# A change to a kernel

A Trainium2 kernel in raw Bass. Each change is traced through the code before it is run; then its result is given, and at the end why.

## The inputs

From the reference program:

~~~python
kernel_name = 'mk_seq_postln_d2_jaxref_r8_107ed4'
~~~

The reference program's inputs, by name, type and shape:

~~~text
L0_attn_x: float32 [16, 256, 128]
L0_attn_W_qkv: float32 [128, 384]
L0_attn_b_qkv: float32 [384]
L0_attn_W_proj: float32 [128, 128]
L0_attn_b_proj: float32 [128]
L0_ffn_q_nw: float32 [255, 128]
L0_ffn_q_nb: float32 [255]
L0_ffn_q_w1: float32 [256, 128, 16]
L0_ffn_q_b1: float32 [256, 16]
L0_ffn_q_w2: float32 [256, 16, 128]
L0_ffn_q_b2: float32 [256, 128]
L0_ffn_k_nw: float32 [255, 128]
L0_ffn_k_nb: float32 [255]
L0_ffn_k_w1: float32 [256, 128, 16]
L0_ffn_k_b1: float32 [256, 16]
L0_ffn_k_w2: float32 [256, 16, 128]
L0_ffn_k_b2: float32 [256, 128]
L0_ffn_v_nw: float32 [255, 128]
L0_ffn_v_nb: float32 [255]
L0_ffn_v_w1: float32 [256, 128, 16]
L0_ffn_v_b1: float32 [256, 16]
L0_ffn_v_w2: float32 [256, 16, 128]
L0_ffn_v_b2: float32 [256, 128]
L0_ffn_f_nw: float32 [255, 128]
L0_ffn_f_nb: float32 [255]
L0_ffn_f_w1: float32 [256, 128, 16]
L0_ffn_f_b1: float32 [256, 16]
L0_ffn_f_w2: float32 [256, 16, 128]
L0_ffn_f_b2: float32 [256, 128]
L1_attn_Wg: float32 [128, 128]
L1_attn_bg: float32 [128]
L1_attn_Wv: float32 [128, 128]
L1_attn_bv: float32 [128]
L1_attn_Wd: float32 [128, 128]
L1_attn_bd: float32 [128]
L1_ffn_Wqkv: float32 [6, 128, 3072]
L1_ffn_q_scale: float32 [6, 64]
L1_ffn_k_scale: float32 [6, 64]
L1_ffn_Wo: float32 [6, 1024, 128]
L1_ffn_ln_g: float32 [6, 128]
L1_ffn_ln_b: float32 [6, 128]
L1_ffn_W1: float32 [6, 128, 682]
L1_ffn_b1: float32 [6, 682]
L1_ffn_W2: float32 [6, 341, 128]
L1_ffn_b2: float32 [6, 128]
~~~

## The kernel

This version passes the check below. Parts that the changes do not touch are left out, as marked.

~~~python
from contextlib import ExitStack
import numpy as np
import concourse.bass as bass
from concourse import mybir
F32 = mybir.dt.float32
BF16 = mybir.dt.bfloat16
F32R = mybir.dt.float32r
U32 = mybir.dt.uint32
I32 = mybir.dt.int32
ALU = mybir.AluOpType
ACT = mybir.ActivationFunctionType
AX_X = mybir.AxisListType.X
SEQS = 16
T = 256
D = 128
# ... lines 16 to 23 left out
A_HEADS = 16
# ... lines 25 to 33 left out
def causal_attention(nc, dram, X, rows_dram, ident):
    with ExitStack() as ctx:
        def sb(name, shape, dt=F32):
            return ctx.enter_context(nc.sbuf_tensor("a_" + name, shape, dt))
# ... lines 38 to 57 left out
        V = sb("V", [128, 2, 2, A_HEADS, 32])
# ... lines 59 to 73 left out
        banks = [ctx.enter_context(nc.psum_tensor(f"a_bank{i}", [128, 512], F32)) for i in range(8)]
# ... lines 75 to 79 left out
        def wait(eng, name, seq, per=1, part=None):
# ... lines 81 to 101 left out
        def _(sp):
# ... lines 103 to 109 left out
            for rows in rows_dram:
                for part in range(4):
                    sp.dma_start(rows.rearrange("(q p n) c -> q p (n c)", q=4, p=128)[part], zeros[:]).then_inc(s["rows_cleared"], 16)
            sp.wait_ge(s["rows_cleared"], 16 * 4 * len(rows_dram))
        @block.tensor
        def _(pe):
# ... lines 116 to 139 left out
            def score_banks(pair, mask, left, right, rows, j, left_late, right_late, par, done):
                gs = range(4) if j == 0 else range(2 * j - 2, 2 * j)
                width = 512 // len(gs)
                masked = slice(0, 128) if j == 0 or mask is mask_k else slice(128, 256)
# ... lines 144 to 148 left out
                for n, g in enumerate(gs):
                    for job, i in pair:
                        at = slice(64 * (i % 2), 64 * (i % 2) + rows)
                        mm = nc.tensor.matmul(banks[job % 4][:, width * n:width * n + width], left[at, par, 2 * g + i // 2, left_late],
                                              right[at, par, 2 * g + i // 2, right_late], start=False, stop=n == len(gs) - 1,
                                              skip_group_check=True)
                        if n == len(gs) - 1:
                            mm.then_inc(s[done], 1)
            def scores(k, par, job):
# ... lines 158 to 169 left out
                if j == 0:
                    score_banks(pair, mask_q, qs, ks, A_ROWS, j, slice(0, 128), slice(0, 128), par, "s_done")
                else:
                    score_banks(pair, mask_q, qs, ks, A_ROWS, j, slice(128, 256), slice(0, 256), par, "s_done")
            def scores_turned(p, was, job):
# ... lines 175 to 184 left out
                if j == 0:
                    score_banks(pair, mask_k, ks, qs, A_AUG, j, slice(128, 256), slice(128, 256), was, "st_done")
                else:
                    score_banks(pair, mask_k, ks, qs, A_AUG, j, slice(0, 128), slice(0, 256), was, "st_done")
            def attend(t, par, G):
# ... lines 190 to 197 left out
                bank, at = banks[6 + G // 2], 256 * (G % 2)
                for tile in range(2):
                    for i in range(4):
                        rhs = PTa[:, par, i, G, :] if tile == 0 else PTb[:, par, i, G, :]
                        mm = nc.tensor.matmul(bank[32 * i:32 * i + 32, at + 128 * tile:at + 256], V[:, par, tile, 4 * G + i, :], rhs,
                                              start=tile == 0, stop=tile == 1, skip_group_check=True)
                mm.then_inc(s["pv_done"], 1)
            def values_turned(t, gp):
# ... lines 206 to 208 left out
                for tile in range(2):
                    for g in range(2):
                        at = 256 * tile + 128 * g
                        mm = nc.tensor.transpose(banks[6 + gp][:, at:at + 128], raw[:, gp, 256 * g + 128 * tile:256 * g + 128 * tile + 128],
# ... lines 213 to 289 left out
        def _(act):
            act.wait_ge(s["bias_done"], 1)
            act.wait_ge(s["memset_done"], 5)
            def first_piece(k, job):
# ... lines 294 to 297 left out
                for g in range(2):
                    G = 2 * (job % 4) + g
# ... lines 300 to 302 left out
            def second_piece(k, job):
# ... lines 304 to 310 left out
                nc.scalar.activation(second[:, job % 2, :], rest[:, job % 2, :], ACT.Copy, scale=later[:, job // 4, 1:2])\
# ... lines 312 to 322 left out
            def take_values(t, gp):
# ... lines 324 to 327 left out
                nc.scalar.activation(raw[:, gp, :], banks[6 + gp][:], ACT.Copy).then_inc(s["raw_ready"], 1)
            def take_turned_back(t):
# ... lines 330 to 333 left out
                nc.scalar.activation(yT[:], banks[6][:, 0:T], ACT.Copy).then_inc(s["yt_ready"], 1)
# ... lines 335 to 361 left out
        def _(pool):
            nc.gpsimd.memset(eps[:], 1e-5).then_inc(s["memset_done"], 1)
            nc.gpsimd.memset(mean_w[:], 1.0 / 128).then_inc(s["memset_done"], 1)
            nc.gpsimd.memset(V[:], 0.0).then_inc(s["memset_done"], 1)
            pool.wait_ge(s["memset_done"], 3)
            nc.gpsimd.memset(V[:, :, :, :, A_DH:A_DH + 1], 1.0).then_inc(s["memset_done"], 1)
# ... lines 368 to 395 left out
        def _(dve):
# ... lines 397 to 400 left out
            def rest_of(k, job):
# ... lines 402 to 408 left out
                for g in range(2):
                    G = 2 * (job % 4) + g
                    cols = slice(256 * g, 256 * g + 256)
# ... lines 412 to 414 left out
            def values(k, par):
# ... lines 416 to 419 left out
                nc.vector.tensor_tensor(V[:, par, :, :, 0:A_DH], banks[4][:, 0:256].rearrange("p (t h d) -> p t h d", t=2, d=A_DH),
# ... lines 421 to 451 left out
            def normalised(t, gp):
                if not live(t):
                    return
                wait(dve, "turned_done", t, 2, gp + 1)
                if gp == 0:
                    wait(dve, "back_done", t - 1)
                turned = banks[6 + gp][:].rearrange("p (t h c) -> p t h c", t=2, c=32)
                nc.vector.reciprocal(rden[:, gp], turned[:, :, :, A_DH]).then_inc(s["rden_ready"], 1)
                wait(dve, "rden_ready", t, 2, gp + 1)
                nc.vector.tensor_tensor(y[:, :, 8 * gp:8 * gp + 8, :], turned[:, :, :, 0:A_DH],
                                        rden[:, gp].unsqueeze(3).to_broadcast([128, 2, 8, A_DH]), ALU.mult).then_inc(s["y_ready"], 1)
# ... lines 463 to 496 left out
            def slot(k, par):
# ... lines 498 to 508 left out
                normalised(t, 0)
                rest_of(k, 6)
                rest_of(k, 7)
                normalised(t, 1)
# ... lines 513 to 556 left out
CHUNKS = 32
CHUNK_LEAVES = LEAVES // CHUNKS
SLOTS = 64
SG = 4
SGROUPS = SLOTS // SG
NT = SEQS * T // 128
PIECES = 3
BROWS = CHUNK_LEAVES * (PIECES + 1)
ROW = D + BROWS // 2
SRING = 2
# ... lines 567 to 573 left out
def standardise(nc, dram, X, XN, ident):
    with ExitStack() as ctx:
        def sb(name, shape, dt=F32):
            return ctx.enter_context(nc.sbuf_tensor("n_" + name, shape, dt))
# ... lines 578 to 585 left out
        ps = ctx.enter_context(nc.psum_tensor("n_ps", [128, 2, 512], F32))
# ... lines 587 to 666 left out
def routed_feed_forwards(nc, dram, src, modules, act_func, rows_dram, out_dram, scattered, gathered, bias_dram, table, pos):
    with ExitStack() as ctx:
        n_mod = len(modules)
        tag = modules[0][0]
        def sb(name, shape, dt=F32):
            return ctx.enter_context(nc.sbuf_tensor(f"{tag}_{name}", shape, dt))
# ... lines 673 to 716 left out
        rows = sb("rows", [128, NT, ROW])
# ... lines 718 to 730 left out
        py = ctx.enter_context(nc.psum_tensor(f"{tag}_ps_y", [128, 512], F32))
# ... lines 732 to 741 left out
        def leaf_rows(m):
            first = CHUNK_LEAVES * PIECES
            return slice(32 * m, 32 * m + first), slice(32 * m + first, 32 * m + 32)
# ... lines 745 to 759 left out
        def _(sp):
# ... lines 761 to 769 left out
            def load_weights(m):
                name, _, half = modules[m]
                quarter = CHUNKS // 4
                for part in range(4):
                    at = CHUNKS * half + quarter * part
                    sp.dma_start(table[:, at:at + quarter, :], dram[name + "_w"][:, quarter * part:quarter * part + quarter, :])\
# ... lines 776 to 811 left out
        def _(pe):
            pe.wait_ge(s["consts_in"], 16 * len(consts))
            pe.wait_ge(s["memset_done"], 5)
            def build_rows(k):
                if k >= 2:
                    pe.wait_ge(s["rows_ready"], k - 1)
                for t in range(4):
                    at = 512 * k + 128 * t
                    mm = nc.tensor.transpose(ph[:, k % 2, 128 * t:128 * t + 128], src[:, at:at + 128], ident[:])
# ... lines 821 to 854 left out
            def turn(q, u):
                r, at = u // 2 % SRING, SG * (u % 2)
# ... lines 857 to 861 left out
                for j in range(SG):
                    nc.tensor.transpose(px[:, 128 * j:128 * j + 128], xrow[:, r, at + j, 0:D], ident[:])
                for j in range(SG):
                    mm = nc.tensor.matmul(pl[0:BROWS, 128 * j:128 * j + 128], xrow[:, r, at + j, D:ROW].bitcast(BF16), ident_b[:],
                                          start=True, stop=True)
                mm.then_inc(s["xt_done"], 1)
            def hidden(q, u):
# ... lines 869 to 874 left out
                for j in range(SG):
                    cols = slice(128 * j, 128 * j + 128)
                    nc.tensor.matmul(ph[:, u % 2, cols], W1[:, u % 2, j, :], xT[:, u % 2, cols], start=j == 0, stop=False,
                                     skip_group_check=True)
                for j in range(SG):
                    cols = slice(128 * j, 128 * j + 128)
# ... lines 881 to 883 left out
            def second(q, u, packed):
# ... lines 885 to 887 left out
                for j in range(SG):
                    cols = slice(128 * j, 128 * j + 128)
                    w = table[:, bass.ds(field(packed, j), 1), 128:256].rearrange("p o n -> p (o n)")
                    nc.tensor.matmul(py[:, cols], hm[:, u % 2, cols], w, start=j == 0, stop=False, skip_group_check=True)
                for j in range(SG):
                    cols = slice(128 * j, 128 * j + 128)
# ... lines 894 to 924 left out
        def _(act):
            w = CHUNKS + BROWS
            def rows_taken(k):
                act.wait_ge(s["rows_done"], k + 1)
                nc.scalar.activation(rows[:, 4 * k:4 * k + 4, 0:D], ph[:, k % 2, :].rearrange("p (t d) -> p t d", d=D), ACT.Copy)\
                    .then_inc(s["rows_ready"], 1)
            def token_onehots(m, g):
# ... lines 932 to 936 left out
                nc.scalar.activation(oc[:, :, 4 * g:4 * g + 4].rearrange("p c t -> p t c"), tiles[:, :, 0:CHUNKS], ACT.Copy)\
                    .then_inc(s["oc_ready"], 1)
                nc.scalar.activation(mod8[:, 4 * g:4 * g + 4, :], tiles[:, :, CHUNKS:], ACT.Copy).then_inc(s["oc_ready"], 1)
            def turned(q, u):
# ... lines 941 to 943 left out
                nc.scalar.activation(xT[:, u % 2, :], px[:], ACT.Copy).then_inc(s["xt_ready"], 1)
                if not isinstance(q, int) or q >= 4:
                    act.wait_ge(s["out_done"], q - 3)
                nc.scalar.activation(ohT[:, u, :], pl[0:BROWS, :], ACT.Copy).then_inc(s["oh_ready"], 1)
# ... lines 948 to 952 left out
            def outputs(q, u):
                act.wait_ge(s["out_done"], q + 1)
                k, odd = u // 2, u % 2
                if odd == 0 and (not isinstance(q, int) or q >= 4):
                    quad = q // UNROLL if isinstance(q, int) else (q - u) // UNROLL
                    act.wait_ge(s[f"y_out{k}"], 16 * quad)
                nc.scalar.activation(yrow[:, k, 512 * odd:512 * odd + 512], py[:], ACT.Copy).then_inc(s["y_ready"], 1)
# ... lines 960 to 964 left out
            def step(q, u):
                if live(q):
                    turned(q, u)
# ... lines 968 to 973 left out
        def _(pool):
# ... lines 975 to 995 left out
            def scatter(m):
# ... lines 997 to 1001 left out
                nc.gpsimd.tensor_copy(rows[:, :, D:ROW].bitcast(BF16), mod8[:]).then_inc(s["mod_ready"], 1)
                pool.wait_ge(s["mod_ready"], m + 2)
                pool.wait_ge(s["pos_ready"], m + 2)
                for t in range(NT):
                    nc.gpsimd.indirect_dma_start(rows_dram[m], bass.IndirectOffsetOnAxis(ap=pos[:, m, t:t + 1], axis=0),
                                                 rows[:, t, :], None).then_inc(scattered[m], 16)
# ... lines 1008 to 1024 left out
        def _(dve):
# ... lines 1026 to 1046 left out
            def positions(m):
                for h in range(2):
                    dve.wait_ge(s["cnt_done"], 2 * m + h + 1)
                    half = slice(16 * h, 16 * h + 16)
# ... lines 1051 to 1138 left out
def leaf_attention(nc, dram, XN, Q, K, V, v_dram, pos, v_arrived):
    with ExitStack() as ctx:
        def sb(name, shape, dt=F32):
            return ctx.enter_context(nc.sbuf_tensor("t_" + name, shape, dt))
# ... lines 1143 to 1164 left out
        def _(pool):
            gather_rows(nc, V, v_dram, pos, 2, v_arrived)
# ... lines 1167 to 1169 left out
        def _(pe):
            pe.wait_ge(s["ident_in"], 16)
            def turned(k):
                if k >= 2:
                    pe.wait_ge(s["qk_ready"], k - 1)
                for n, rows in enumerate((Q, K)):
                    for t in range(2):
                        at = 256 * n + 128 * t
                        mm = nc.tensor.transpose(ps_qk[:, k % 2, at:at + 128], rows[:, 2 * k + t, :], ident[:])
# ... lines 1179 to 1188 left out
            def weights_turned(k):
# ... lines 1190 to 1192 left out
                for tq in range(2):
                    for tk in range(2):
                        at = T * tk + 128 * tq
                        mm = nc.tensor.transpose(ps_t[:, k % 2, at:at + 128], Pn[:, k % 2, tq, 128 * tk:128 * tk + 128], ident[:])
                mm.then_inc(s["pt_done"], 1)
            def attend(k):
# ... lines 1199 to 1202 left out
                for t in range(2):
                    mm = nc.tensor.matmul(ps_o[:, k % 2, 0:T], V[:, 2 * k + t, :], PT[:, k % 2, t, :], start=t == 0, stop=t == 1)
                mm.then_inc(s["o_done"], 1)
            for i in range(SEQS + 3):
                if i < SEQS:
                    turned(i)
# ... lines 1209 to 1215 left out
        def _(act):
            def turned(k):
# ... lines 1218 to 1220 left out
                nc.scalar.activation(QK[:, k % 2, :], ps_qk[:, k % 2, :], ACT.Copy).then_inc(s["qk_ready"], 1)
# ... lines 1222 to 1228 left out
            def weights_turned(k):
# ... lines 1230 to 1232 left out
                nc.scalar.activation(PT[:, k % 2].rearrange("p a t -> p (a t)"), ps_t[:, k % 2, :], ACT.Copy).then_inc(s["pt_ready"], 1)
            for i in range(SEQS + 2):
                if i < SEQS:
                    turned(i)
# ... lines 1237 to 1241 left out
        def _(dve):
# ... lines 1243 to 1250 left out
            def normalised(k):
                dve.wait_ge(s["p_ready"], 2 * k + 2)
                nc.vector.reciprocal(rden[:, k % 2], den[:, k % 2]).then_inc(s["rden_ready"], 1)
                dve.wait_ge(s["rden_ready"], k + 1)
                if k >= 2:
                    dve.wait_ge(s["pt_done"], k - 1)
                for t in range(2):
                    nc.vector.tensor_scalar(Pn[:, k % 2, t, :], P[:, k % 2, t, :], rden[:, k % 2, t:t + 1], None, ALU.mult)\
                        .then_inc(s["pn_ready"], 1)
# ... lines 1260 to 1263 left out
            for i in range(SEQS + 3):
                if 1 <= i < SEQS + 1:
                    maxima(i - 1)
                if 1 <= i < SEQS + 1:
                    normalised(i - 1)
                if i >= 3:
                    residual(i - 3)
def add_and_norm(nc, dram, X, Y, tag, ident, leaf=None, out=None, s_out=None):
    with ExitStack() as ctx:
        def sb(name, shape, dt=F32):
            return ctx.enter_context(nc.sbuf_tensor(f"{tag}_{name}", shape, dt))
# ... lines 1275 to 1281 left out
        ps = ctx.enter_context(nc.psum_tensor(f"{tag}_ps", [128, 2, 512], F32))
        ps_var = ctx.enter_context(nc.psum_tensor(f"{tag}_var", [128, 2, 512], F32))
        ps_rstd = ctx.enter_context(nc.psum_tensor(f"{tag}_spread", [128, 2, 512], F32))
        names = "memset_done turned presum r_ready mean_done xc_ready xsq_ready var_done std_ready rstd_ready spread_done x_ready".split()
# ... lines 1286 to 1303 left out
        def _(pe):
            pe.wait_ge(s["memset_done"], 2)
            def turned(b):
# ... lines 1307 to 1311 left out
                mm.then_inc(s["turned"], 1)
# ... lines 1313 to 1333 left out
            for i in range(NB + 4):
                if leaf is not None and i < NB:
                    turned(i)
# ... lines 1337 to 1376 left out
        def _(dve):
# ... lines 1378 to 1380 left out
            def summed(b):
                dve.wait_ge(s["turned"], b + 1)
# ... lines 1383 to 1413 left out
def fast_feedforward_block(nc, dram, X, rows_dram, out_dram, scattered, gathered, arrived, bias_dram, ident):
    with ExitStack() as ctx:
        XN = ctx.enter_context(nc.sbuf_tensor("b_XN", [128, SEQS * T], F32))
        Q = ctx.enter_context(nc.sbuf_tensor("b_Q", [128, NT, D], F32))[:]
        table = ctx.enter_context(nc.sbuf_tensor("b_table", [128, 2 * CHUNKS, 256], F32))[:]
        pos = ctx.enter_context(nc.sbuf_tensor("b_pos", [128, 3, NT], U32))
        half = CHUNKS // 2
        K = table[:, 0:half, :].rearrange("p c (a d) -> p (c a) d", d=D)
        V = table[:, half:CHUNKS, :].rearrange("p c (a d) -> p (c a) d", d=D)
        standardise(nc, dram, X, XN, ident)
        routed_feed_forwards(nc, dram, XN, [("q", Q, 1), ("k", K, 0), ("v", V, 1)], ACT.Relu, rows_dram, out_dram,
                             scattered[0:3], gathered, bias_dram[0:3], table, pos)
        leaf_attention(nc, dram, XN, Q, K, V, out_dram[2], pos, arrived[0])
# ... lines 1427 to 1473 left out
def gated_scan(nc, dram, X, X0, W_whole, s_w, ident, W, bias):
    with ExitStack() as ctx:
        def sb(name, shape, dt=F32):
            return ctx.enter_context(nc.sbuf_tensor("c_" + name, shape, dt))
# ... lines 1478 to 1488 left out
        ps = ctx.enter_context(nc.psum_tensor("c_gates", [128, GATE_BANKS, 512], F32))
# ... lines 1490 to 1584 left out
        def _(dve):
            def scanned(b):
# ... lines 1587 to 1595 left out
                for half in range(2):
                    cols = slice(T * half, T * half + T)
# ... lines 1598 to 1632 left out
HEADS = 16
DH = 64
WIN = 32
INNER = HEADS * DH
HP = HEADS // 2
# ... lines 1638 to 1640 left out
HEAD_COLS = HP * DH
# ... lines 1642 to 1646 left out
def local_attention_layers(nc, dram, X, XM, W_whole, s_w):
    with ExitStack() as ctx:
        def sb(name, shape, dt=F32):
            return ctx.enter_context(nc.sbuf_tensor(name, shape, dt))
# ... lines 1651 to 1653 left out
        Wo = sb("d_Wo", [128, HP, 128])
        W1a = sb("d_W1a", [128, HID])
        W1g = sb("d_W1g", [128, HID])
        W2 = sb("d_W2", [128, HCH, 128])
        vecs_n = sb("d_vecs_n", [128, 2])
        vecs_g = sb("d_vecs_g", [128, HCH])
        vecs_a = sb("d_vecs_a", [128, HCH + 1])
        qkscale = sb("d_qkscale", [128, 2, DH])
        rot_const = sb("d_rot_const", [128, 2, 2, 2, DH])
        rot = sb("d_rot", [128, 2, 2, 2, DH])
        mask = sb("d_mask", [128, DH], BF16)
        mask_rows = sb("d_mask_rows", [128, 2, 128], BF16)
        ident = sb("d_ident", [128, 128])
        centre = sb("d_centre", [128, 128])
        eps = sb("d_eps", [128, 1])
        preload = sb("d_preload", [128, 3])
        xs = sb("d_xs", [128, 128])
        xs_large = sb("d_xs_large", [128, 128])
        xs_rest = sb("d_xs_rest", [128, 128])
        xs_high = sb("d_xs_high", [128, 2, 128], F32R)
        xs_low = sb("d_xs_low", [128, 2, 128], F32R)
        sq = sb("d_sq", [128, 2, INNER])
        rs = sb("d_rs", [128, 2, INNER])
        rc = sb("d_rc", [128, 2, 2, INNER])
        ss = sb("d_ss", [128, 2, HEADS])
        length = sb("d_length", [128, 2, HEADS])
        norm = sb("d_norm", [128, 2, HEADS])
        inv = sb("d_inv", [128, 2, 2, HEADS])
        QT = sb("d_QT", [128, HP, 128])
        KT = sb("d_KT", [128, HP, WIN + 256])
        sc = sb("d_sc", [128, 2, HP, DH])
        mx = sb("d_mx", [128, HEADS])
        P = sb("d_P", [128, HP, 2, DH])
        den = sb("d_den", [128, HEADS])
        rden = sb("d_rden", [128, HEADS])
        PT = sb("d_PT", [128, HP, 128])
        V = sb("d_V", [128, 2, 2, HEAD_COLS])
        VW = sb("d_VW", [128, 2, 4, HEAD_COLS])
        OT = sb("d_OT", [128, HP, 128])
        xs2 = sb("d_xs2", [128, 128])
        xsq = sb("d_xsq", [128, 128])
        xsq_sum = sb("d_xsq_sum", [128, 1])
        std = sb("d_std", [128, 1])
        rstd = sb("d_rstd", [128, 1])
        xh = sb("d_xh", [128, 128])
        xn = sb("d_xn", [128, 2, 128])
        G = sb("d_G", [128, HCH, 128])
        H = sb("d_H", [128, HCH, 128])
        pair = [ctx.enter_context(nc.psum_tensor(f"d_pair{i}", [128, 2, 512], F32)) for i in range(4)]
        k_pair, q_pair, v_pair, kt_pair, qt_pair, s_pair, pt_pair, o_pair = (pair[i] for i in (3, 2, 2, 2, 0, 1, 0, 0))
        proj_bank, down_bank, centred_bank = pair[1][:, 0, :], pair[1][:, 0, :], pair[1][:, 1, :]
        gate_bank, up_bank = pair[2][:, 1, :], pair[3][:, 0, :]
        names = """w_in wo_in w1a_in w1g_in w2_in vecs_n_in vecs_g_in vecs_a_in qks_in consts_in memset_done tables
            w_cut w_high w_split xs_ready xs_large xs_rest xs_high xs_split
            q0_done q1_done k0_done k1_done v0_done v1_done rq0_ready rq1_ready rk0_ready rk1_ready sq0_ready sq1_ready sk0_ready sk1_ready
            ssq_ready ssk_ready len_ready norm_ready inv_ready addq_ready addk_ready finq_ready fink_ready
            tq_done tk_done qt_ready kt_ready s_done mx_ready sc_ready p_ready den_ready rden_ready pt_done pt_ready
            v0_ready v1_ready vw_in0 vw_in1 pn_ready pv_done ot_ready proj_done xm_ready xs2_ready
            mean_done xsq_ready std_ready rstd_ready xh_ready xht_done xn_ready upa_done upg_done g_ready h_ready down_done x_ready
            sqrt_loaded gelu_loaded exp_loaded gate_pe gate_pool gate_sp""".split()
        s = {n: ctx.enter_context(nc.semaphore("d_" + n)) for n in names}
        ctx.callback(clear_semaphores, nc, s)
        def wait(eng, name, t, ahead=0, per=1, part=None):
            tile = t.k + ahead
            if isinstance(tile, int) and not 0 <= tile < TILES:
                return
            eng.wait_ge(s[name], tile * per + (per if part is None else part) + (X_READY_AHEAD if name == "x_ready" else 0))
        class Tile:
            def __init__(self, l, b, par, behind):
                shift = (par - behind) // 2
                self.k = l * 32 + b * 2 + par - behind
                self.par = (par - behind) % 2
                self.b, self.l = (b + shift if shift else b), l
                if isinstance(self.b, int) and self.b < 0:
# ... lines 1728 to 1791 left out
        def columns(stream, t, shift=0):
            lo = PAD + 128 * t.par - shift
            return stream[:, t.b, lo:lo + 128]
        def heads(flat):
            return flat.rearrange("p (h d) -> p h d", d=DH)
        def flat_pair(ps):
            return ps[:].rearrange("p a n -> p (a n)")
        block = ctx.enter_context(nc.Block())
        @block.sync
        def _(sp):
            sp.dma_start(ident[:], dram["ident"]).then_inc(s["consts_in"], 16)
            sp.dma_start(rot_const[:], dram["rotary"]).then_inc(s["consts_in"], 16)
            sp.dma_start(mask[:], dram["window_mask"]).then_inc(s["consts_in"], 16)
            sp.dma_start(mask_rows[:], dram["window_rows"]).then_inc(s["consts_in"], 16)
            sp.dma_start(centre[:], dram["centre"]).then_inc(s["consts_in"], 16)
            def of_layer(name, l):
                return dram[name][bass.ds(l, 1)]
            def load_projections(l):
                if isinstance(l, int) and l == 0:
                    sp.wait_ge(s_w, 16)
                    sp.sem_inc(s["w_in"], 16)
                else:
                    sp.dma_start(W_whole[:], of_layer("Wqkv", l).rearrange("o p c n -> p (o c) n")).then_inc(s["w_in"], 16)
                sp.dma_start(qkscale[:], of_layer("qk_scale", l).rearrange("o a d -> (o a d)").partition_broadcast(128)
                             .rearrange("p (a d) -> p a d", a=2)).then_inc(s["qks_in"], 16)
            def spread(t):
                if not t.live:
                    return
                wait(sp, "v0_ready", t)
                sp.sem_inc(s["gate_sp"], 1)
                wait(sp, "v1_ready", t)
                sp.sem_inc(s["gate_sp"], 1)
                wait(sp, "pv_done", t, -2)
                sp.sem_inc(s["gate_sp"], 1)
                done = s[f"vw_in{t.par}"]
                for odd in range(2):
                    at = 64 * odd
                    if t.par == 1:
# ... lines 1830 to 1837 stand in the diff
                if t.live and t.first:
                    sp.wait_ge(s["w_split"], W_CHUNKS * t.l + W_CHUNKS)
                    sp.sem_inc(s["gate_sp"], 1)
                    sp.wait_ge(s["tables"], 8 * t.l + 8)
                    sp.sem_inc(s["gate_sp"], 1)
                    load_projections(t.l + 1)
                t = tile(3)
                if t.live and t.first:
                    wait(sp, "proj_done", t, -1)
                    sp.sem_inc(s["gate_sp"], 1)
                    sp.dma_start(Wo[:], of_layer("Wo", t.l).rearrange("o (h p) n -> p (o h) n", p=128)).then_inc(s["wo_in"], 16)
                t = tile(4)
                if t.live and t.first:
                    wait(sp, "xn_ready", t, -1)
                    sp.sem_inc(s["gate_sp"], 1)
                    sp.dma_start(vecs_n[:], of_layer("vecs_n", t.l).rearrange("o p n -> p (o n)")).then_inc(s["vecs_n_in"], 16)
                    wait(sp, "upg_done", t, -1)
                    sp.sem_inc(s["gate_sp"], 1)
                    sp.dma_start(W1g[:], of_layer("W1", t.l)[:, :, HID:].rearrange("o p n -> p (o n)")).then_inc(s["w1g_in"], 16)
                t = tile(5)
                if t.live and t.first:
                    wait(sp, "upa_done", t, -1)
                    sp.sem_inc(s["gate_sp"], 1)
                    sp.dma_start(W1a[:], of_layer("W1", t.l)[:, :, 0:HID].rearrange("o p n -> p (o n)")).then_inc(s["w1a_in"], 16)
                    wait(sp, "g_ready", t, -1, HCH)
                    sp.sem_inc(s["gate_sp"], 1)
                    sp.dma_start(vecs_g[:], of_layer("vecs_g", t.l).rearrange("o p n -> p (o n)")).then_inc(s["vecs_g_in"], 16)
                    wait(sp, "down_done", t, -1)
                    sp.sem_inc(s["gate_sp"], 1)
                    sp.dma_start(W2[:], of_layer("W2", t.l).rearrange("o p c n -> p (o c) n")).then_inc(s["w2_in"], 16)
                    wait(sp, "x_ready", t, -1)
                    sp.sem_inc(s["gate_sp"], 1)
                    sp.dma_start(vecs_a[:], of_layer("vecs_a", t.l).rearrange("o p n -> p (o n)")).then_inc(s["vecs_a_in"], 16)
# ... lines 1871 to 1875 left out
        def _(pe):
# ... lines 1877 to 1921 left out
            def turn(ps, source, done):
                for hp in range(HP):
                    mm = nc.tensor.transpose(ps[:, hp // 4, (hp % 4) * 128:(hp % 4) * 128 + 128], source(hp), ident[:])
                mm.then_inc(s[done], 1)
            def queries_turned(t):
                if not t.live:
                    return
                wait(pe, "finq_ready", t)
                wait(pe, "ot_ready", t, -2)
                if t.edge:
                    wait(pe, "qt_ready", t, -1)
                turn(qt_pair, lambda hp: rc[:, t.par, 0, hp * 128:hp * 128 + 128], "tq_done")
            def keys_turned(t):
                if not t.live:
                    return
                wait(pe, "fink_ready", t)
                wait(pe, "sq0_ready", t, 1)
                wait(pe, "v1_ready", t)
                if t.edge:
                    wait(pe, "v0_ready", t)
                    wait(pe, "kt_ready", t, -1)
                turn(kt_pair, lambda hp: rc[:, t.par, 1, hp * 128:hp * 128 + 128], "tk_done")
            def scores(t):
                if not t.live:
                    return
                wait(pe, "kt_ready", t)
                wait(pe, "qt_ready", t)
                wait(pe, "xm_ready", t, -2)
                wait(pe, "xn_ready", t, -3)
                if t.edge:
                    wait(pe, "sc_ready", t, -1)
                pe.sem_inc(s["gate_pe"], 1)
                for odd in range(2):
                    half = slice(64 * odd, 64 * odd + 64)
                    nc.tensor.matmul(s_pair[:, odd, :], mask_rows[half, t.par, :], mask[half, :].unsqueeze(1).to_broadcast([64, HP, DH]),
                                     start=True, stop=False, skip_group_check=True)
                at = 128 * t.par
                for hp in range(HP):
                    for odd in range(2):
# ... lines 1961 to 1967 stand in the diff
                mm.then_inc(s["s_done"], 1)
            def probabilities_turned(t):
                if not t.live:
                    return
                wait(pe, "pn_ready", t)
                wait(pe, "qt_ready", t, 1)
# ... lines 1974 to 1983 stand in the diff
                wait_spread(pe, t)
                wait(pe, "pt_ready", t)
                pe.sem_inc(s["gate_pe"], 1)
# ... lines 1987 to 1996 stand in the diff
                if not t.live:
                    return
                if t.first:
                    pe.wait_ge(s["wo_in"], 16 * t.l + 16)
                wait(pe, "ot_ready", t)
                wait(pe, "x_ready", t, -3)
                if t.edge:
                    wait(pe, "sc_ready", t, 1)
                    wait(pe, "xm_ready", t, -1)
                for hp in range(HP):
                    mm = nc.tensor.matmul(proj_bank[:, 0:128], Wo[:, hp, :], OT[:, hp, :], start=hp == 0, stop=hp == HP - 1)
                mm.then_inc(s["proj_done"], 1)
            def centred(t):
                if not t.live:
                    return
                wait(pe, "xs2_ready", t, per=2)
                wait(pe, "sc_ready", t, 2)
                if t.edge:
                    wait(pe, "xh_ready", t, -1)
                nc.tensor.matmul(centred_bank[:, 0:128], xs2[:], centre[:], start=True, stop=True).then_inc(s["mean_done"], 1)
            def normalised_turned(t):
                if not t.live:
                    return
                wait(pe, "xh_ready", t)
                nc.tensor.transpose(centred_bank[:, 128:256], xh[:], ident[:]).then_inc(s["xht_done"], 1)
            def hidden(t, W1, ps, done):
                for c in range(HCH):
                    mm = nc.tensor.matmul(ps[0:HROWS[c], 128 * c:128 * c + 128], W1[:, 128 * c:128 * c + HROWS[c]], xn[:, t.par, :],
                                          start=True, stop=True)
                mm.then_inc(s[done], 1)
            def hidden_up(t):
                if not t.live:
                    return
                if t.first:
                    pe.wait_ge(s["w1a_in"], 16 * t.l + 16)
                wait(pe, "xn_ready", t)
                wait(pe, "sk0_ready", t, 5)
                if t.edge:
                    wait(pe, "h_ready", t, -1, HCH)
                hidden(t, W1a, up_bank, "upa_done")
            def hidden_gate(t):
                if not t.live:
                    return
                if t.first:
                    pe.wait_ge(s["w1g_in"], 16 * t.l + 16)
                wait(pe, "xn_ready", t)
# ... lines 2043 to 2080 left out
        def _(act):
# ... lines 2082 to 2098 left out
            def take_queries_turned(t):
# ... lines 2100 to 2103 left out
                nc.scalar.activation(QT[:].rearrange("p h t -> p (h t)"), flat_pair(qt_pair), ACT.Copy).then_inc(s["qt_ready"], 1)
            def take_keys_turned(t):
# ... lines 2106 to 2108 left out
                wait(act, "s_done", t, -1)
                at = WIN + 128 * t.par
                nc.scalar.activation(KT[:, :, at:at + 128], kt_pair[:].rearrange("p a (h t) -> p (a h) t", t=128), ACT.Copy)\
                    .then_inc(s["kt_ready"], 1)
            def load_exp(t):
                if not t.live:
                    return
                nc.scalar.activation(preload[:, 2:3], eps[:], ACT.Exp).then_inc(s["exp_loaded"], 1)
            def exponentials(t):
                if not t.live:
                    return
                wait(act, "sc_ready", t)
                wait(act, "pt_done", t, -1)
                wait(act, "den_ready", t, -1)
                for odd in range(2):
                    ins = nc.scalar.activation(P[:, :, odd, :], sc[:, odd, :, :], ACT.Exp, scale=8.0)
                ins.then_inc(s["p_ready"], 1)
            def take_values(t, j):
                if not t.live:
                    return
                wait(act, f"v{j}_done", t)
                wait(act, "pv_done", t, -2)
                wait_earlier_spread(act, t)
                nc.scalar.activation(V[:, t.par, j, :], v_pair[:, j, :], ACT.Copy).then_inc(s[f"v{j}_ready"], 1)
            def take_probabilities_turned(t):
                if not t.live:
                    return
                wait(act, "pt_done", t)
                wait(act, "pv_done", t, -1)
                nc.scalar.activation(PT[:].rearrange("p h t -> p (h t)"), flat_pair(pt_pair), ACT.Copy).then_inc(s["pt_ready"], 1)
            def take_attention_turned(t):
                if not t.live:
                    return
                wait(act, "pv_done", t)
                wait(act, "proj_done", t, -1)
                nc.scalar.activation(OT[:].rearrange("p h t -> p (h t)"), flat_pair(o_pair), ACT.Copy).then_inc(s["ot_ready"], 1)
            def squares_centred(t):
                if not t.live:
                    return
                wait(act, "mean_done", t)
                wait(act, "std_ready", t, -1)
                nc.scalar.activation(xsq[:], centred_bank[:, 0:128], ACT.Square, accum_out=xsq_sum[:]).then_inc(s["xsq_ready"], 1)
            def load_sqrt(t):
                if not t.live:
                    return
                nc.scalar.activation(preload[:, 0:1], eps[:], ACT.Sqrt).then_inc(s["sqrt_loaded"], 1)
            def deviation(t):
                if not t.live:
                    return
                wait(act, "xsq_ready", t)
                wait(act, "rstd_ready", t, -1)
                nc.scalar.activation(std[:], xsq_sum[:], ACT.Sqrt, bias=eps[:, 0:1], scale=1.0 / 128).then_inc(s["std_ready"], 1)
            def normalised(t):
                if not t.live:
                    return
                if t.first:
                    act.wait_ge(s["vecs_n_in"], 16 * t.l + 16)
                wait(act, "xht_done", t)
                wait(act, "upa_done", t, -2)
                wait(act, "upg_done", t, -2)
                nc.scalar.activation(xn[:, t.par, :], centred_bank[:, 128:256], ACT.Identity, bias=vecs_n[:, 1:2], scale=vecs_n[:, 0:1]).then_inc(s["xn_ready"], 1)
            def gate(t):
                if not t.live:
                    return
                nc.scalar.activation(preload[:, 1:2], eps[:], ACT.Gelu).then_inc(s["gelu_loaded"], 1)
                if t.first:
                    act.wait_ge(s["vecs_g_in"], 16 * t.l + 16)
                wait(act, "upg_done", t)
                wait(act, "h_ready", t, -1, HCH)
                for c in range(HCH):
                    r = HROWS[c]
                    nc.scalar.activation(G[0:r, c, :], gate_bank[0:r, 128 * c:128 * c + 128], ACT.Gelu,
                                         bias=vecs_g[0:r, c:c + 1]).then_inc(s["g_ready"], 1)
            def slot(tile):
# ... lines 2183 to 2195 left out
                normalised(tile(5))
# ... lines 2197 to 2202 left out
        def _(pool):
            nc.gpsimd.memset(eps[:], 1e-5).then_inc(s["memset_done"], 1)
            nc.gpsimd.memset(KT[:, :, 0:WIN], 0.0).then_inc(s["memset_done"], 1)
            nc.gpsimd.memset(X[:, :, 0:PAD], 0.0).then_inc(s["memset_done"], 1)
            nc.gpsimd.memset(XM[:, :, 0:PAD], 0.0).then_inc(s["memset_done"], 1)
            nc.gpsimd.memset(VW[:, 0, 0, :], 0.0).then_inc(s["memset_done"], 1)
            pool.wait_ge(s["memset_done"], 5)
            def two_halves(t, target, source, ready):
                for half in range(2):
# ... lines 2212 to 2214 left out
                    rows = slice(64 * half, 64 * half + 64)
                    nc.gpsimd.tensor_copy(target[rows], columns(source, t, half)[rows]).then_inc(s[ready], 1)
# ... lines 2217 to 2236 left out
            def add_sine_part(t, half, qk):
# ... lines 2238 to 2243 left out
                halves = lambda flat: flat.rearrange("p (h a d) -> p h a d", a=2, d=DH // 2)
# ... lines 2245 to 2247 left out
            def unit_length(t, half, qk):
# ... lines 2249 to 2254 left out
                nc.gpsimd.tensor_tensor(heads(rc[:, t.par, half, :]), heads(rc[:, t.par, half, :]),
                                        inv[:, t.par, half, :].unsqueeze(2).to_broadcast([128, HEADS, DH]), ALU.mult)\
# ... lines 2257 to 2277 left out
        def _(dve):
# ... lines 2279 to 2306 left out
            def rotated(t, half, qk, j):
# ... lines 2308 to 2315 left out
                cols = slice(512 * j, 512 * j + 512)
                for cs, target in ((0, rc[:, t.par, half, cols]), (1, rs[:, half, cols])):
                    ins = nc.vector.tensor_tensor(heads(target), heads(ps[:, j, :]),
                                                  rot[:, t.par, half, cs, :].unsqueeze(1).to_broadcast([128, HP, DH]), ALU.mult)
# ... lines 2320 to 2336 left out
            def row_maxima(t):
# ... lines 2338 to 2341 left out
                nc.vector.tensor_reduce(mx[:], s_pair[:].rearrange("p a (h n) -> p (a h) n", n=DH), AX_X, ALU.max)\
                    .then_inc(s["mx_ready"], 1)
            def centred_scores(t):
# ... lines 2345 to 2348 left out
                nc.vector.tensor_tensor(sc[:].rearrange("p a h n -> p (a h) n"), s_pair[:].rearrange("p a (h n) -> p (a h) n", n=DH),
                                        mx[:].unsqueeze(2).to_broadcast([128, HEADS, DH]), ALU.subtract)\
                    .then_inc(s["sc_ready"], 1)
            def denominators(t):
                if not t.live:
                    return
                wait(dve, "p_ready", t)
                nc.vector.tensor_reduce(den[:], P[:].rearrange("p h a d -> p (h a) d"), AX_X, ALU.add).then_inc(s["den_ready"], 1)
                wait(dve, "den_ready", t)
                nc.vector.reciprocal(rden[:], den[:]).then_inc(s["rden_ready"], 1)
            def normalised(t):
                if not t.live:
                    return
                wait(dve, "rden_ready", t)
                probabilities = P[:].rearrange("p h a d -> p (h a) d")
                nc.vector.tensor_tensor(probabilities, probabilities, rden[:].unsqueeze(2).to_broadcast([128, HEADS, DH]), ALU.mult)\
                    .then_inc(s["pn_ready"], 1)
            def add_attention(t):
# ... lines 2367 to 2369 left out
                nc.vector.tensor_tensor(columns(XM, t), columns(X, t), proj_bank[:, 0:128], ALU.add).then_inc(s["xm_ready"], 1)
# ... lines 2371 to 2374 left out
                nc.vector.reciprocal(rstd[:], std[:]).then_inc(s["rstd_ready"], 1)
                wait(dve, "rstd_ready", t)
                wait(dve, "xht_done", t, -1)
                nc.vector.tensor_scalar(xh[:], centred_bank[:, 0:128], rstd[:, 0:1], None, ALU.mult).then_inc(s["xh_ready"], 1)
            def gated(t):
                if not t.live:
                    return
                dve.wait_ge(s["vecs_a_in"], 16 * t.l + 16)
                wait(dve, "upa_done", t)
                wait(dve, "down_done", t, -1)
                for c in range(HCH):
                    r = HROWS[c]
                    wait(dve, "g_ready", t, 0, HCH, c + 1)
                    nc.vector.scalar_tensor_tensor(H[0:r, c, :], up_bank[0:r, 128 * c:128 * c + 128], vecs_a[0:r, c:c + 1],
                                                   G[0:r, c, :], ALU.add, ALU.mult).then_inc(s["h_ready"], 1)
            def add_feed_forward(t):
                if not t.live:
                    return
                wait(dve, "down_done", t)
                wait(dve, "xm_ready", t)
                nc.vector.scalar_tensor_tensor(columns(X, t), down_bank[:, 0:128], vecs_a[:, HCH:HCH + 1], columns(XM, t), ALU.add, ALU.add)\
                    .then_inc(s["x_ready"], 1)
            def slot(tile):
                add_attention(tile(4))
                rotated(tile(1), 1, "k", 1)
                squared_lengths(tile(1), 1, "k")
                squared_lengths(tile(1), 0, "q")
                gated(tile(6))
                split_weights(tile(1), ("v1",))
                row_maxima(tile(2))
                inverse_lengths(tile(1))
                centred_scores(tile(2))
# ... lines 2407 to 2419 stand in the diff
    inv_freq = (np.float32(1.0) / np.float32(10000.0) ** (half / np.float32(DH))).astype(np.float32)
    t = np.arange(T, dtype=np.float32)
    freqs = t[:, None] * inv_freq[None, :]
    freqs = np.concatenate([freqs, freqs], -1)
    base = (half + np.float32(0.4 * DH)) / np.float32(1.4 * DH)
    power = (t - T // 2) / np.float32(WIN // 2)
    scale = base[None, :] ** power[:, None]
    scale = np.concatenate([scale, scale], -1).astype(np.float32)
    cos, sin = np.cos(freqs), np.sin(freqs)
    sign = np.where(np.arange(DH) < DH // 2, 1.0, -1.0).astype(np.float32)
    rotary = np.zeros((128, 2, 2, 2, DH), np.float32)
    for par in range(2):
        rows = slice(128 * par, 128 * par + 128)
        for half_, s in ((0, scale), (1, np.float32(1.0) / scale)):
            rotary[:, par, half_, 0] = cos[rows] * s[rows]
            rotary[:, par, half_, 1] = sin[rows] * sign * s[rows]
    query = np.arange(WIN)[:, None]
    slot = np.arange(2 * WIN)[None, :]
    seen = (slot >= query) & (slot <= query + WIN)
    first = seen & (slot >= WIN)
    mask = np.tile(np.where(np.concatenate([seen, first]), 0.0, -1e30), (2, 1)).astype(mybir.dt.np(BF16))
    tokens = np.arange(128)
    row_of = np.stack([tokens % WIN + np.where(tokens < WIN, WIN, 0), tokens % WIN])
    rows = np.tile((np.arange(2 * WIN)[:, None, None] == row_of[None]).astype(np.float32), (2, 1, 1)).astype(mybir.dt.np(BF16))
    centre = np.eye(128, dtype=np.float32) - np.float32(1.0 / 128)
    return {"ident": np.eye(128, dtype=np.float32), "rotary": rotary, "window_mask": mask, "window_rows": rows, "centre": centre}
def layouts_d(i):
    a = lambda n: np.asarray(i["L1_ffn_" + n])
    w = a("Wqkv").reshape(LAYERS, D, 3, 2, 512)
    v = a("Wqkv").reshape(LAYERS, D, 3, HP, 2, DH)[:, :, 2].transpose(0, 1, 3, 2, 4).reshape(LAYERS, D, 2, HEAD_COLS)
    chunks = {"q0": w[:, :, 0, 0], "q1": w[:, :, 0, 1], "k0": w[:, :, 1, 0], "k1": w[:, :, 1, 1], "v0": v[:, :, 0], "v1": v[:, :, 1]}
    one_more = lambda x: np.concatenate([x, x[:1]])
    out = {"Wqkv": one_more(np.stack([chunks[n] for n in CHUNK_OF], 2))}
    out["qk_scale"] = one_more(np.stack([a("q_scale"), a("k_scale")], 1))
    out["Wo"] = a("Wo")
# ... lines 2455 to 2515 left out
~~~

## The check

Each version is built for the chip and then run in the instruction-level simulator with its race detector on. The run must end, and the outputs must be finite and agree with the reference within bounds. A version can fail by a data race, a semaphore race, a deadlock, NaN or inf, wrong values, a read of memory that it has not written, or a refusal by the build. The simulator fills memory that was never written with NaN and refuses most reads of bytes that still belong to an earlier tile.

## Change 1, to the kernel above

~~~diff
--- before.py
+++ after.py
@@ -1830,8 +1830,8 @@
                         sp.dma_start(VW[at:at + 32, 1, 0, :], V[96:128, 0, odd, :]).then_inc(done, 16)
                     sp.dma_start(VW[at + 32:at + 64, t.par, 0, :], V[0:32, t.par, odd, :]).then_inc(done, 16)
                     sp.dma_start(VW[at:at + 64, t.par, 2, :], V[32:96, t.par, odd, :]).then_inc(done, 16)
-                sp.dma_start(VW[64:128, t.par, 1, :], V[0:64, t.par, 1, :]).then_inc(done, 16)
-                sp.dma_start(VW[0:64, t.par, 3, :], V[64:128, t.par, 0, :]).then_inc(done, 16)
+                sp.dma_start(VW[64:128, t.par, 1, :], V[0:64, t.par, 0, :]).then_inc(done, 16)
+                sp.dma_start(VW[0:64, t.par, 3, :], V[64:128, t.par, 1, :]).then_inc(done, 16)
             def slot(tile):
                 spread(tile(2))
                 t = tile(2)
@@ -1961,7 +1961,7 @@
                         rows = slice(64 * odd, 64 * odd + 64)
                         for w in range(4):
                             mm = nc.tensor.matmul(
-                                s_pair[WIN * w:WIN * w + WIN, odd, hp * DH:hp * DH + DH],
+                                s_pair[WIN * w:WIN * w + WIN, odd ^ (w & 1), hp * DH:hp * DH + DH],
                                 QT[rows, hp, WIN * w:WIN * w + WIN],
                                 KT[rows, hp, at + WIN * w:at + WIN * w + 2 * WIN], start=False, stop=hp == HP - 1,
                                 skip_group_check=True)
@@ -1974,10 +1974,11 @@
                 if t.edge:
                     wait(pe, "ot_ready", t, -1)
                 turn(pt_pair, lambda hp: P[:, hp, :, :].rearrange("p a d -> p (a d)"), "pt_done")
-            def window_values(t, w, odd):
-                if (w, odd) in ((1, 0), (3, 1)):
-                    return V[64 * odd:64 * odd + 64, t.par, odd, :]
-                return VW[64 * odd:64 * odd + 64, t.par, w, :]
+            def window_values(t, w, half):
+                rows = slice(64 * half, 64 * half + 64)
+                if (w, half) in ((1, 0), (3, 1)):
+                    return V[rows, t.par, 1 - half, :]
+                return VW[rows, t.par, w, :]
             def attend(t):
                 if not t.live:
                     return
@@ -1987,10 +1988,11 @@
                 turned = flat_pair(o_pair)
                 for hp in range(HP):
                     for w in range(4):
-                        for odd in range(2):
-                            rows = slice(64 * odd, 64 * odd + 64)
+                        for half in range(2):
+                            rows = slice(64 * half, 64 * half + 64)
+                            odd = half ^ (w & 1)
                             at = 128 * hp + WIN * w
-                            mm = nc.tensor.matmul(turned[rows, at:at + WIN], window_values(t, w, odd)[:, hp * DH:hp * DH + DH],
+                            mm = nc.tensor.matmul(turned[64 * odd:64 * odd + 64, at:at + WIN], window_values(t, w, half)[:, hp * DH:hp * DH + DH],
                                                   PT[rows, hp, WIN * w:WIN * w + WIN], start=True, stop=True)
                 mm.then_inc(s["pv_done"], 1)
             def project(t):
@@ -2407,13 +2409,13 @@
                 split_weights(tile(0), ("q1", "k0", "q0", "k1"))
                 tables(tile(0))
                 rotated(tile(0), 0, "q", 1)
-                denominators(tile(2))
-                normalised(tile(2))
                 add_feed_forward(tile(6))
                 rotated(tile(0), 0, "q", 0)
                 layernorm(tile(4))
                 split_weights(tile(0), ("v0",))
                 rotated(tile(0), 1, "k", 0)
+                denominators(tile(2))
+                normalised(tile(2))
             run_by_layer(dve, slot)
 def constants():
     half = np.arange(0, DH, 2, dtype=np.float32)
~~~

### Trace

1. The diff by hunk.
   - `spread`: the sources of the last two DMAs swap head group. `VW[64:128, par, 1]` now takes `V[0:64, par, 0]`, and `VW[0:64, par, 3]` takes `V[64:128, par, 1]`.
   - `scores`: the output bank index of `s_pair` becomes `odd ^ (w & 1)`.
   - `window_values`: the parameter is now a partition half, and the direct read becomes `V[rows, t.par, 1 - half, :]`.
   - `attend`: loops over `half`, computes `odd = half ^ (w & 1)`, and writes `turned[64 * odd:64 * odd + 64, ...]`.
   - DVE `slot`: `denominators(tile(2))` and `normalised(tile(2))` move from before `add_feed_forward(tile(6))` to the end.

2. Scores. For w=0 and w=2, odd=0 goes to bank half 0 and odd=1 to half 1, as before. For w=1 and w=3, odd=0 goes to half 1 and odd=1 to half 0. Each (w, bank half) pair still gets one product per hp, at columns 64·hp, on partitions 32w to 32w+31. Coverage is 4 × 2 × 8 blocks with none written twice. The first trip, hp=0, odd=0, w=1, writes partitions 32:64 of bank 1, columns 0:64. The last, hp=7, odd=1, w=3, writes partitions 96:128 of bank 0, columns 448:512.

3. Does the mask still lie under every block? Both mask matmuls write all 128 partitions and all 512 columns, one per bank, with `start=True`. `constants()` tiles both `mask` and `mask_rows` by `(2, 1)`, so the two banks get equal values. The Trainium skill's PSUM page says a first matmul clears the bits of its bank and quadrants, sets its columns, and later matmuls without the flag add. The swapped blocks therefore add onto the correct mask, and no accumulation bit is missing.

4. DVE and ACT on the scores. `row_maxima` reduces `(a h)` groups of 64 per partition, `centred_scores` subtracts the same group, and `exponentials` copies `sc[:, odd]` to `P[:, :, odd, :]`. `den`, `rden` and `normalised` use `(h a)` consistently. A token in window 1 simply has its two heads in exchanged `a` positions. No row mixes heads, so softmax is unchanged.

5. The turned probabilities. Transposing `P[:, hp, :, :]` as `(a d)` puts slot d of half a at partition 64a+d of PT. For window w that half holds head `half ^ (w & 1)`, which is exactly `odd` in the new `attend`.

6. Values, all eight cases. Window w covers tile tokens 32(w-1) to 32(w+1)-1.
   - w=0 and w=2: odd=half, and VW slots 0 and 2 are filled by unchanged DMAs.
   - w=1, half 0: odd=1, tokens 0:64, read from `V[0:64, par, 1]`, since 1-half=1.
   - w=1, half 1: odd=0, read from `VW[64:128, par, 1]`, filled from `V[0:64, par, 0]`.
   - w=3, half 0: odd=1, read from `VW[0:64, par, 3]`, filled from `V[64:128, par, 1]`.
   - w=3, half 1: odd=0, read from `V[64:128, par, 0]`, since 1-half=0.
   Every case gives the right head and tokens.

7. Output placement. `turned[64*odd...]` at column 128·hp+32w receives 64 head dimensions on the partitions of head `odd`, so OT and `Wo` stay matched. Both operands start at 64·half and the output at 64·odd; these are starts of 0 or 64, legal row and column tiles. Each matmul has `start=True, stop=True` and disjoint bytes, so clearing the bank's bits leaves finished data intact.

8. Ordering of V and VW. `spread` waits for `v0_ready` and `v1_ready` before its DMAs, so swapping the sources needs no new wait. The number of increments on `vw_in` is unchanged. `attend` keeps `wait_spread(pe, t)`, and both groups of V were already read directly. `take_values` waits for `pv_done` of t-2 and for the earlier spread before overwriting.

9. Do different PE row tiles now meet in one bank and quadrant? In `attend`, w=0, half=1 uses rows 64:128 and writes partitions 64:128; next, w=1, half=0 uses rows 0:64 and writes the same partitions of the same bank, at columns 32 further on. Before, row tile equalled column tile, so quadrants differed. In `scores`, the mask from rows 64:128 writes bank 1, and hp=0, odd=0, w=1 then writes its quadrant 1 from rows 0:64. The Trainium skill's PSUM page says such concurrent writes can collide on hardware, with no stall. Its TensorE page also says matmuls start and complete in program order, so the bytes are ordered in the queue. Whether the check treats these overlapping tiles as a conflict cannot be read from the code. This remains an open risk.

10. The DVE move. `pn_ready(2)` now comes after `down_done(6)`, the `layernorm(4)` waits and `rotated(tile(0))`. A cycle needs PE to issue `probabilities_turned(2)` ahead of down(6), centred(4) or projections of tile 0. The PE slot order is left out. `probabilities_turned` waits for `qt_ready` of the next tile, which places it after `queries_turned(1)`, late in the chain. No cycle follows from printed lines.

11. Does the move drop an implied ordering? `exponentials` waits explicitly on `den_ready` and `pt_done` of t-1 before rewriting P. The pair `den_ready`/`rden_ready` stays inside the moved functions. Both `rden` accesses remain on DVE in the same relative order, and the next `reciprocal` is separated by its own waits.

12. Weighing. The index algebra closes in all eight cases, and the semaphore counts are unchanged. The riskiest new access is the upper-half write from row tile 0 directly after row tile 64. Issue and completion in program order on the TensorE queue covers its data, but the row-tile collision rule makes B the chief alternative, followed by a deadlock through the unseen PE order. The forecast is a narrow pass.

Verdict before the run: it passes the check (chance of passing: 57 in 100).

### Result

The version failed with a data race.

~~~text
PsumBankConflict: PSUM bank conflict (core 0): PE WRITE(d_pair0) and the earlier PE WRITE(d_pair0) both use PSUM bank 0, partitions 64-95, and nothing orders them: the earlier instruction is PE instruction #5473 and engine PE is only synchronized with PE instructions through #5402. PSUM collision: two Tensor Engine matmuls from different row tiles (stationary operands at SBUF partitions 64 and 0, tiling mode 64x64) write the same PSUM bank quadrant (partitions 64-127 and 64-127) without ordering. The PE array runs different row tiles of one tiling mode concurrently; on trn2 this is NRT error 1004 (PSUM_COLLISION) at 4 or more fp32 columns per matmul and silently wrong sums at 1-2 columns.
Prior Instruction I-12280 :  PE Matmult out=[dt.float32@d_pair0_set+65536:[[1024, 64], [1, 32]]] in=[dt.float32@d_PT_set+65536:[[1024, 64], [1, 32]], dt.float32@d_VW_set+262144:[[4096, 64], [1, 64]]] start_tensor_calc=True stop_tensor_calc=True tile_size=(64, 64) tile_position=(64, 64) 
Current Instruction I-12281 :  PE Matmult out=[dt.float32@d_pair0_set+65568:[[1024, 64], [1, 32]]] in=[dt.float32@d_PT_set+32:[[1024, 64], [1, 32]], dt.float32@d_V_set+512:[[2048, 64], [1, 64]]] start_tensor_calc=True stop_tensor_calc=True tile_size=(64, 64) tile_position=(0, 64) 
~~~

## Trying a fix

Step 9 of the trace found this fault: I-12280 is `attend` at w=0, half=1 (position (64, 64)), and I-12281 is w=1, half=0 (position (0, 64)). Both write bank 0, partitions 64-127, of `d_pair0`. Even and odd windows need separate banks, and the copy into `OT` has to match.

~~~diff
--- before.py
+++ after.py
@@ -1986,5 +1986,4 @@
                 wait(pe, "pt_ready", t)
                 pe.sem_inc(s["gate_pe"], 1)
-                turned = flat_pair(o_pair)
                 for hp in range(HP):
                     for w in range(4):
@@ -1992,6 +1991,6 @@
                             rows = slice(64 * half, 64 * half + 64)
                             odd = half ^ (w & 1)
-                            at = 128 * hp + WIN * w
-                            mm = nc.tensor.matmul(turned[64 * odd:64 * odd + 64, at:at + WIN], window_values(t, w, half)[:, hp * DH:hp * DH + DH],
+                            at = DH * hp + WIN * (w // 2)
+                            mm = nc.tensor.matmul(o_pair[64 * odd:64 * odd + 64, w & 1, at:at + WIN], window_values(t, w, half)[:, hp * DH:hp * DH + DH],
                                                   PT[rows, hp, WIN * w:WIN * w + WIN], start=True, stop=True)
                 mm.then_inc(s["pv_done"], 1)
@@ -2144,5 +2143,8 @@
                 wait(act, "pv_done", t)
                 wait(act, "proj_done", t, -1)
-                nc.scalar.activation(OT[:].rearrange("p h t -> p (h t)"), flat_pair(o_pair), ACT.Copy).then_inc(s["ot_ready"], 1)
+                windows = OT[:].rearrange("p h t -> p (h t)").rearrange("p (g a c) -> p a g c", a=2, c=WIN)
+                for a in range(2):
+                    ins = nc.scalar.activation(windows[:, a, :, :], o_pair[:, a, :].rearrange("p (g c) -> p g c", c=WIN), ACT.Copy)
+                ins.then_inc(s["ot_ready"], 1)
             def squares_centred(t):
                 if not t.live:
~~~

Bank 0 now takes only windows 0 and 2, bank 1 only windows 1 and 3, so each bank and partition half is written from one row tile. The copy maps column 64·hp + 32·(w//2) of bank w & 1 back to token 32·w of `OT`, and `ot_ready` still rises once per tile. In `scores` each bank quadrant has one row tile after the mask, whose tiles span more columns. The moved DVE calls could still deadlock later; that is the main remaining risk. Chance of passing: 80 in 100.

The patched version passed the check.

The run confirms that the banked output and the two copies into `OT` pass together; the patched version was not run on a chip. The patch cures the fault: within an `attend`, each bank and partition half has one row tile, with no wait added. Separate banks are not the only cure, though: a wait for completion between the two row tiles would order them too. It gives up the single copy into `OT` for two, with `ot_ready` raised on the second. The deadlock that the forecast feared did not appear, though no run tested the DVE move alone.

## Why change 1 failed

The rule, in the Trainium skill's PSUM page: two TensorE writes from different row tiles of one tiling mode into one bank and quadrant collide, even at disjoint columns, and queue order does not protect them. Before the change, row half and output half in `attend` were both `odd`, so its different row tiles always wrote different partitions. A chip would be harmed: 32 fp32 columns per matmul is in the range where that page gives error 1004.

The trace in hindsight. Step 9 found the pair but left it as "an open risk". It offset the row-tile rule with "matmuls start and complete in program order, so the bytes are ordered in the queue". The PSUM page states that different row tiles may not access one bank at the same time and that software must synchronise them; the TensorE page describes such tiles running concurrently. Nothing in the `attend` loop waits between the two matmuls, so the collision was decidable. Step 12 repeated the error, saying that program order on the queue "covers its data", and ranked the collision below a pass.

Step 7 holds on legal starts and on the accumulation bits, but legal tile starts and disjoint bytes do not settle a bank-and-quadrant hazard. Two small slips changed nothing: the trip that step 2 calls the first is only the first with an odd w, since the loop begins at w=0, and `mask_rows` in step 3 is tiled by `(2, 1, 1)`. Step 10 is also too narrow when it says that a cycle needs one of its PE orders: one could close through ACT, if `take_probabilities_turned(tile(2))` stood ahead of `deviation(tile(4))`, and the order of ACT's slot is left out as well.

Step 9's second pair, in `scores`, is weaker. The new `odd ^ (w & 1)` gives each (bank, window) pair one row tile throughout the hp loop, but for odd windows it differs from the mask's row tile. The mask is one 64-row matmul over 128 columns, a different tile shape; the message's rule concerns one tiling mode. The patched version leaves those lines alone, and it passed.

To carry over. When a change alters a matmul's row tile or the bank or partitions that it writes, list the row tile of every write into each PSUM bank and quadrant; two unsynchronised row tiles of one tiling mode there are a collision even when columns are disjoint and issue is in order.
